# A change to a kernel

A Trainium2 kernel in raw Bass. Each change is traced through the code before it is run; then its result is given, and at the end why.

## The inputs

From the reference program:

~~~python
kernel_name = 'mk_lm_tower_d2_tok_ids1024_r4_f5b028'
~~~

The reference program's inputs, by name, type and shape:

~~~text
x: int32 [4, 512]
L0_tok_weight: float32 [50257, 256]
L0_attn_W_qkva: float32 [768, 256]
L0_attn_gamma: float32 [256]
L0_ffn_q_node_w: float32 [15, 256]
L0_ffn_q_node_b: float32 [15]
L0_ffn_q_w1: float32 [16, 256, 64]
L0_ffn_q_b1: float32 [16, 64]
L0_ffn_q_w2: float32 [16, 64, 256]
L0_ffn_q_b2: float32 [16, 256]
L0_ffn_k_node_w: float32 [15, 256]
L0_ffn_k_node_b: float32 [15]
L0_ffn_k_w1: float32 [16, 256, 64]
L0_ffn_k_b1: float32 [16, 64]
L0_ffn_k_w2: float32 [16, 64, 256]
L0_ffn_k_b2: float32 [16, 256]
L0_ffn_v_node_w: float32 [15, 256]
L0_ffn_v_node_b: float32 [15]
L0_ffn_v_w1: float32 [16, 256, 64]
L0_ffn_v_b1: float32 [16, 64]
L0_ffn_v_w2: float32 [16, 64, 256]
L0_ffn_v_b2: float32 [16, 256]
L1_attn_adaptive_scale: float32 [16]
L1_attn_Wq: float32 [1024, 256]
L1_attn_bq: float32 [1024]
L1_attn_Wk: float32 [1024, 256]
L1_attn_bk: float32 [1024]
L1_attn_Wv: float32 [1024, 256]
L1_attn_bv: float32 [1024]
L1_attn_Wo: float32 [256, 1024]
L1_attn_bo: float32 [256]
L1_attn_gamma: float32 [256]
L1_attn_beta: float32 [256]
L1_ffn_w_gate: float32 [704, 256]
L1_ffn_w_up: float32 [704, 256]
L1_ffn_w_down: float32 [256, 704]
~~~

## The kernel

This version passes the check below. Parts that the changes do not touch are left out, as marked.

~~~python
from contextlib import ExitStack
import concourse.bass as bass
from concourse import mybir
F32 = mybir.dt.float32
F32R = mybir.dt.float32r
U32 = mybir.dt.uint32
I32 = mybir.dt.int32
ALU = mybir.AluOpType
ACT = mybir.ActivationFunctionType
AX = mybir.AxisListType
P = 128
NSEQ, SEQ, D = 4, 512, 256
NBLK = SEQ // P
KD = D // P
SPLIT = 2
E1 = 3 * D
LEAVES, LEAFW, DEPTH = 16, 64, 4
# ... lines 18 to 20 left out
TREE = 32
RT = 3 * TREE
NNODE = 48
FAR = 2.0 ** 120
HEADS, HDIM = 16, 64
PAIRS = HEADS // 2
QUARTERS = 4
UNITS = HEADS * NBLK
FF = 704
FPB = 16
# ... lines 31 to 39 stand in the diff
NCH3 = 8 * 1024 // CH
LN_EPS = 1e-5
class Banks:
    def __init__(self, filled, emptied):
        self.filled_sem, self.emptied_sem = filled, emptied
        self.before = [0] * 8
    def layer(self, order, times=NSEQ):
        if hasattr(self, "place"):
            self.before = [n + self.times * k for n, k in zip(self.before, self.per)]
        self.times = times
        self.place, self.per = {}, [0] * 8
        for what, bank in order:
            assert what not in self.place
            self.place[what] = (bank, self.per[bank])
            self.per[bank] += 1
        return BankLayer(self, dict(self.place), list(self.per), list(self.before))
class BankLayer:
    def __init__(self, banks, place, per, before):
        self.banks, self.place, self.per, self.before = banks, place, per, before
    def count(self, what, b, more):
        bank, n = self.place[what]
        return b * self.per[bank] + (self.before[bank] + n + more)
    def room(self, what, b):
        return self.banks.emptied_sem[self.place[what][0]], self.count(what, b, 1)
    def filled(self, what, b):
        return self.banks.filled_sem[self.place[what][0]], self.count(what, b, 1)
    def emptied(self, what, b):
        return self.banks.emptied_sem[self.place[what][0]], self.count(what, b, 2)
    def fill(self, what):
        return self.banks.filled_sem[self.place[what][0]]
    def empty(self, what):
        return self.banks.emptied_sem[self.place[what][0]]
class Steps:
    def __init__(self, sem):
        self.sem, self.base = sem, 0
    def start(self, b, per):
        self.b, self.per, self.n = b, per, 0
# ... lines 77 to 79 left out
    def link(self, eng, ins):
        self.n += 1
        ins.then_inc(self.sem, 1)
        eng.wait_ge(self.sem, self.b * self.per + (self.base + self.n))
# ... lines 84 to 109 left out
        piece = [("norm", u - norm)] if norm <= u < norm + 11 else []
# ... lines 111 to 118 left out
def build(nc, ids, table, w1qkva, gamma1, node_w, node_b, w2raw, route, b1, b2, w3raw, bq, bk, bv,
          ascale_row, ascale_part, bo, gamma3, beta3, w_gate, w_up, w_down, ident_in, out):
    with ExitStack() as ctx:
        def region(name, cols, dt):
            return ctx.enter_context(nc.sbuf_tensor(name, [P, cols], dt))
        def sem(name):
            return ctx.enter_context(nc.semaphore(name))
        opnd = region("operands", 41472, F32R)
        data = region("data", 10240, F32)
        small = region("small", 600, F32)
        idx = region("token_ids", NSEQ * NBLK, I32)
        def cut(tensor, at, *shape):
            n = 1
            for s in shape:
                n *= s
            ap = tensor[:, at:at + n]
            names = "abcd"[:len(shape)]
            if len(shape) == 1:
                return ap
            return ap.rearrange(f"p ({' '.join(names)}) -> p {' '.join(names)}",
                                **{c: s for c, s in zip(names[1:], shape[1:])})
        def f32(ap):
            return ap.bitcast(F32)
        h = cut(data, 0, NSEQ * NBLK, D)
        xn = cut(data, 4096, NBLK, D)
        A0 = 5120
        raw = cut(data, A0 + 2048, 3, CH)
        gate = cut(data, A0, KD, SEQ)
# ... lines 147 to 149 left out
        xT = cut(opnd, 24576, SPLIT, KD, SEQ)
# ... lines 151 to 168 left out
        p3 = cut(data, A0, 2, SEQ)
        pn3 = cut(data, A0 + 1024, 2, SEQ)
        att = cut(data, A0 + 2048, SEQ)
        att_lo = cut(data, A0 + 2560, SEQ)
        rawl = cut(data, A0, 4, CH)
        xnext = cut(data, A0 + 3840, NBLK, D)
        h_after = cut(data, 0, NSEQ * NBLK + NBLK, D)
        rows3 = cut(data, A0 + 3072, 3, D)
        wgu = cut(opnd, 0, SPLIT, KD, 2 * FF)
# ... lines 178 to 190 stand in the diff
        var_e = small[:, 160:164]
        rstd = small[:, 164:168]
        sdev = small[:, 168:172]
        coef = small[:, 172:176]
        neg_half = small[:, 176:180]
        pos_half = small[:, 180:184]
        gam1 = small[:, 184:186]
# ... lines 198 to 210 left out
        bank = [ctx.enter_context(nc.psum_tensor(f"bank{k}", [P, 512], F32)) for k in range(8)]
        banks = Banks([sem(f"bank_filled{k}") for k in range(8)], [sem(f"bank_emptied{k}") for k in range(8)])
# ... lines 213 to 216 left out
        order = [(("xT", k), k) for k in range(KD)] + [("node", 2), ("selT", 3), ("takT", 4)]
# ... lines 218 to 224 left out
        L3first = banks.layer([(s, {"xT": 4, "Q": 5, "K": 2, "V": 3, "S": 0}[s[0]] + (s[-1] if s[0] in ("xT", "V", "S") else 0))
                               for s in FIRST3], 1)
        order = []
        for s in PE_STEPS3:
            if s[0] == "PV":
                if s[1] % 2 == 0:
                    order.append((("PV", s[1] // 2), 4))
            elif s[0] == "O":
                if s[1] == PAIRS - 1:
                    order.append((("O", s[2]), 6 + s[2]))
# ... lines 235 to 245 stand in the diff
        w1_in = sem("w1_in")
        route_in = sem("route_in")
        route_lo_moved = sem("route_lo_moved")
        raw_in = [sem(f"raw_in{s}") for s in range(4)]
        raw_hi = sem("raw_hi")
        raw_lo = sem("raw_lo")
# ... lines 252 to 254 left out
        var_ready = sem("var_ready")
        rstd_ready = sem("rstd_ready")
# ... lines 257 to 271 left out
        pn_ready = sem("pn_ready")
        att_shift = sem("att_shift")
        att_ready = sem("att_ready")
        att_hi = sem("att_hi")
        at_ready = sem("at_ready")
        w3_prepared_q = sem("w3_prepared_q")
        w3_hi = sem("w3_hi")
# ... lines 279 to 312 stand in the diff
                m = 0 if kind == "gate" else FF
                return [([(q[:, (n - n0) * D + k * P:(n - n0) * D + (k + 1) * P], (n - n0) * P, P)
                          for n in range(n0, n1)],
                         [(P, 0, (n1 - n0) * P, lambda s, k=k: wgu[:, s, k, m + n0 * P:m + n1 * P])])
                        for k in range(KD)]
            if kind == "tails":
                return [([(q[:, k * P:(k + 1) * P], 0, P)],
                         [(P, m * FTAIL, FTAIL, lambda s, k=k, m=m: wgu[:, s, k, m * FF + 5 * P:(m + 1) * FF])
                          for m in range(2)]) for k in range(KD)]
            cols = slice(part * P, (part + 1) * P)
            return [([(q[:, c * P:c * P + (P if c < FK - 1 else FTAIL)], c % 3 * P, P if c < FK - 1 else FTAIL)
                      for c in range(3 * t, 3 * t + 3)],
                     [(P, c % 3 * P, P, lambda s, c=c: wdn[:, s, c, cols]) if c < FK - 1 else
                      (FTAIL, c % 3 * P, P, lambda s, c=c: wdn[0:FTAIL, s, c, cols])
                      for c in range(3 * t, 3 * t + 3)]) for t in range(2)]
        def w2_flat(part):
# ... lines 329 to 334 stand in the diff
            for rows, c0, c1 in ((P, 0, 3),) if t == 0 else ((P, 3, 5), (FTAIL, 5, 6)):
                yield (hqT[0:rows, part, c0:c1, :],
                       bank[6 + t][0:rows, (c0 - 3 * t) * P:(c1 - 3 * t) * P].rearrange("p (c q) -> p c q", q=P))
        def tree_out(act, f, b):
            for o in range(KD if f < 2 else NBLK):
                act.wait_ge(*L2.filled(("tree", f, o), b))
                if f < 2:
                    act.activation((qT, kT)[f][:, 0, o, :], bank[o][:, :], ACT.Copy,
                                   scale=D ** -0.5 if f == 0 else 1.0).then_inc(tree_hi, 1)
# ... lines 344 to 346 left out
        def _(sp):
            sp.dma_start(idx[:, :], ids).then_inc(ids_in, 16)
            sp.dma_start(raw.rearrange("p a b -> p (a b)"), w1qkva).then_inc(w1_in, 16)
            sp.wait_ge(setup_done, 3)
            for dst, src in ((ident, ident_in), (gam1, gamma1), (nodew[:, :, 0:3 * NODES], node_w),
# ... lines 352 to 354 left out
                sp.dma_start(dst, src).then_inc(consts_in, 16)
            for f in range(3):
                rows = TREE * f
                sp.dma_start(scan.rearrange("p a b -> p (a b)")[0:RT, :], route[f]).then_inc(route_in, 16)
                sp.wait_ge(route_in, 16 * (3 * f + 1))
# ... lines 360 to 362 left out
                sp.wait_ge(route_split, f + 1)
                row = TREE * f + LEAVES + 1
                sp.dma_start(f32(route_w[row:row + 1, f, :]), f32(route_lo[row:row + 1, :])).then_inc(route_lo_moved, 16)
                sp.wait_ge(route_lo_moved, 16 * (f + 1))
            sp.dma_start(cut(data, A0, 3, D)[0:RT], b2).then_inc(consts_in, 16)
            sp.wait_ge(w1_ready, 2)
            with sp.Fori(0, NSEQ) as b:
                for k in range(6):
                    sp.wait_ge(raw_lo, b * 6 + k + 1)
                    sp.dma_start(raw[:, k % 3, :], w2raw[:, bass.ds(b * (6 * CH) + k * CH, CH)]
                                 ).then_inc(raw_in[k % 3], 16)
            for k in range(NCH3):
                if k < 4:
                    sp.wait_ge(*L2.emptied(("PV", 3), NSEQ - 1))
                    if k == 0:
                        sp.wait_ge(*L2.emptied(("PV", 2), NSEQ - 1))
                else:
                    sp.wait_ge(w3_prepared, k - 4 + 1)
# ... lines 381 to 395 stand in the diff
        @block.gpsimd
        def _(pool):
            pool.memset(neg_half, -0.5).then_inc(setup_done, 1)
            pool.memset(pos_half, 0.5).then_inc(setup_done, 1)
            pool.wait_ge(ids_in, 16)
            pool.wait_ge(setup_done, 3)
            def root(b, dst, src, exponent):
                return pool.tensor_tensor(dst, src, exponent, ALU.pow)
# ... lines 404 to 407 left out
            with pool.Fori(0, NSEQ) as b:
                pool.wait_ge(var_ready, b + 1)
                root(b, sdev, mv[:, :, 1], pos_half)
                root(b, rstd, var_e, neg_half).then_inc(rstd_ready, 1)
                for k in range(6):
                    pool.wait_ge(raw_hi, b * 6 + k + 1)
                    at = bass.ds(b * 6 * CH + k * CH, CH)
                    pool.tensor_tensor(w2_flat(1)[:, at], raw[:, k % 3, :], f32(w2_flat(0)[:, at]),
                                       ALU.subtract).then_inc(raw_lo, 1)
            with pool.Fori(0, NSEQ) as b:
                pool.wait_ge(var_ready, b + (NSEQ + 1))
                root(b, rstd, var_e, neg_half).then_inc(rstd_ready, 1)
            pool.wait_ge(var_ready, 2 * NSEQ + 1)
            root(0, rstd, var_e, neg_half).then_inc(rstd_ready, 1)
            def weights(u, b):
                pool.wait_ge(rinv_ready, b * UNITS + (u + 1))
                if u >= 2:
                    pool.wait_ge(*L3.filled(("T", u - 2), b))
                pool.sem_inc(pool_step, 1)
                pool.tensor_scalar(pn3[:, u % 2, :], p3[:, u % 2, :], rinv[:, u % 4:u % 4 + 1], 1.0,
                                   ALU.mult, ALU.mult).then_inc(pn_ready, 1)
            weights(0, 0)
            weights(1, 0)
            with pool.Fori(0, NSEQ) as b:
                for s_ in POOL_STEPS3:
                    if s_[0] == "S":
                        weights(s_[1], b)
                    elif s_[0] == "root":
                        pool.wait_ge(var_ready, b * 2 + (2 * NSEQ + 2))
                        root(b, rstd, var_e, neg_half).then_inc(rstd_ready, 1)
                    elif s_[1] < NBLK:
                        pool.tensor_tensor(xn[:, s_[1], :], xnext[:, s_[1], :], rows3[:, 0, :], ALU.add)
                    else:
                        hb = h[:, bass.ds(b * NBLK + (s_[1] - NBLK), 1), :].rearrange("p a d -> p (a d)")
# ... lines 442 to 450 stand in the diff
                pe.matmul(dst, stat(0), mov(0), start=start, stop=False, **kw)
                pe.matmul(dst, stat(0), mov(1), start=False, stop=False, **kw)
                return pe.matmul(dst, stat(1), mov(0), start=False, stop=stop, **kw)
            def turn_x(L, b, ready, base, per=NBLK):
                for k in range(KD):
                    pe.wait_ge(*L.room(("xT", k), b))
                for i in range(NBLK):
                    if i % (NBLK // per) == 0:
                        pe.wait_ge(ready, b * per + (base + i // (NBLK // per) + 1))
                    for k in range(KD):
                        mm = pe.transpose(bank[L.place[("xT", k)][0]][:, i * P:(i + 1) * P],
                                          xn[:, i, k * P:(k + 1) * P], ident)
                        if i == NBLK - 1:
                            mm.then_inc(L.fill(("xT", k)), 1)
            pe.wait_ge(consts_in, 16 * 10)
            pe.wait_ge(w1_ready, 2)
            with pe.Fori(0, NSEQ) as b:
                turn_x(L1, b, xn_ready, 0)
                for k in range(KD):
                    pe.wait_ge(*L1.emptied(("xT", k), b))
                for c in range(KD):
                    for what, e in (("a", 2 * KD + c), ("kv", KD + c), ("q", c)):
                        pe.wait_ge(*L1.room((what, c), b))
                        dst = bank[L1.place[(what, c)][0]]
                        for k in range(KD):
                            mm = product(dst[:, :], lambda s: w1[:, s, k, e * P:(e + 1) * P],
# ... lines 477 to 480 left out
                for c in range(KD):
                    pe.wait_ge(*L1.emptied(("q", c), b))
                    for i in range(NBLK):
                        mm = pe.transpose(bank[i // 2][:, i % 2 * D + c * P:i % 2 * D + (c + 1) * P],
# ... lines 485 to 584 left out
            def step3(s_, L, b, first):
# ... lines 586 to 627 left out
                elif what == "T":
# ... lines 629 to 631 left out
                    for kb in range(NBLK):
                        mm = pe.transpose(bank[2 + u % 2][:, kb * P:(kb + 1) * P],
                                          pn3[:, u % 2, kb * P:(kb + 1) * P], ident)
                    mm.then_inc(L.fill(s_), 1)
                elif what == "PV":
# ... lines 637 to 642 left out
                    pe.wait_ge(*L.emptied(("T", 2 * s_[1] + 1), b))
                    for kb in range(NBLK):
                        for s in range(SPLIT):
                            mm = pe.matmul(bank[4][:, half * D:(half + 1) * D],
                                           vs[:, head // 4 % 2, kb, head % 4, :], pT3[:, half, s, kb, :],
                                           start=(kb == 0 and s == 0), stop=(kb == NBLK - 1 and s == 1))
                    if half == 1:
                        mm.then_inc(L.fill(("PV", head)), 1)
                elif what == "O":
                    _, pair, t = s_
                    if pair == 0:
                        pe.wait_ge(*L.room(("O", t), b))
                    pe.wait_ge(at_ready, b * PAIRS + pair + 1)
                    for i in (2 * t, 2 * t + 1):
                        mm = product(bank[6 + i // 2][:, i % 2 * D:(i % 2 + 1) * D],
# ... lines 658 to 660 left out
                        if pair == PAIRS - 1 and i % 2:
                            mm.then_inc(L.fill(("O", i // 2)), 1)
            for s_ in FIRST3:
                step3(s_, L3first, 0, True)
            with pe.Fori(0, NSEQ) as b:
                for s_ in PE_STEPS3:
# ... lines 667 to 674 stand in the diff
                        mm = pe.transpose(bank[n_banks % 2][0:rows, at:at + P], src, ident)
# ... lines 676 to 703 stand in the diff
                    for t in range(2):
                        pe.wait_ge(*L4.emptied(("hT", i, t), b))
                    for c in range(FK):
                        rows = P if c < FK - 1 else FTAIL
# ... lines 708 to 719 stand in the diff
                act.wait_ge(*L.filled(("xT", k), b))
                src = bank[L.place[("xT", k)][0]][:, :]
                if scale is None:
                    ins = act.activation(xT[:, 0, k, :], src, ACT.Copy)
                else:
                    ins = act.activation(xT[:, 0, k, :], src, ACT.Identity, scale=scale[:, k:k + 1])
                ins.then_inc(xhi_ready, 1)
            def x_hi(L, b, base, scale=None):
                for k in range(KD):
                    x_hi_part(L, b, base, k, scale)
# ... lines 730 to 733 left out
            with act.Fori(0, NSEQ) as b:
                x_hi(L1, b, 0, gam1)
                for c in range(KD):
                    act.wait_ge(*L1.filled(("a", c), b))
                    act.activation(gate[:, c, :], bank[L1.place[("a", c)][0]][:, :], ACT.Sigmoid
                                   ).then_inc(L1.empty(("a", c)), 1)
# ... lines 740 to 768 left out
            def hi3(s_, L, b, first):
# ... lines 770 to 777 left out
                elif what == "V":
                    _, quarter, t = s_
# ... lines 780 to 790 left out
                elif what == "T":
                    u = s_[1]
                    act.wait_ge(*L.filled(s_, b))
# ... lines 794 to 796 left out
                elif what == "PV":
                    head = s_[1] // 2
                    act.wait_ge(*L.filled(("PV", head), b))
                    act.activation(att_lo[0:HDIM, :], bank[4][HDIM:P, :], ACT.Identity,
                                   bias=bvs[HDIM:P, head:head + 1]).then_inc(att_shift, 1)
                elif what == "pair":
                        head = 2 * s_[1] + 1
                        act.wait_ge(*L.emptied(("PV", head), b))
# ... lines 805 to 810 left out
                act.activation(w3_flat(0)[:, k * CH:(k + 1) * CH], rawl[:, k % 4, :], ACT.Copy
                               ).then_inc(w3_hi, 1)
            for s_ in FIRST3:
                hi3(s_, L3first, 0, True)
            with act.Fori(0, NSEQ) as b:
                for s_ in ACT_STEPS3:
# ... lines 817 to 853 stand in the diff
            def link(ins):
                steps.link(dve, ins)
            for k in range(8):
                dve.sem_inc(banks.emptied_sem[k], 1)
            dve.sem_inc(raw_lo, 3)
            def moments(src):
                for i in range(NBLK):
                    ins = dve.bn_stats(stats[:, i, :], src(i))
                link(ins)
                dve.memset(var_e, 0.0)
                for i in range(NBLK):
                    ins = dve.bn_aggr(mv[:, i, :], stats[:, i, :])
                link(ins)
                dve.tensor_scalar(var_e, mv[:, :, 1], LN_EPS, None, ALU.add).then_inc(var_ready, 1)
            def h_at(b, i, n=1):
                ap = h[:, bass.ds(b * NBLK + i, n), :]
                return ap.rearrange("p a d -> p (a d)")
            def normalize(b, mult, done):
                for i in range(NBLK):
                    dve.tensor_scalar(xn[:, i, :], h_at(b, i), mv[:, i, 0:1], mult[:, i:i + 1],
                                      ALU.subtract, ALU.mult).then_inc(done, 1)
            def x_lo_part(L, b, base, k, scale=None):
                dve.wait_ge(*L.filled(("xT", k), b))
                dve.wait_ge(xhi_ready, b * KD + (base + k + 1))
                src = bank[L.place[("xT", k)][0]][:, :]
                if scale is None:
                    ins = dve.tensor_tensor(xT[:, 1, k, :], src, f32(xT[:, 0, k, :]), ALU.subtract)
                else:
                    ins = dve.scalar_tensor_tensor(xT[:, 1, k, :], src, scale[:, k:k + 1],
                                                   f32(xT[:, 0, k, :]), ALU.mult, ALU.subtract)
                ins.then_inc(L.empty(("xT", k)), 1)
            def x_lo(L, b, base, scale=None):
                for k in range(KD):
                    x_lo_part(L, b, base, k, scale)
# ... lines 888 to 1050 left out
            def lo3(s_, L, b, first):
# ... lines 1052 to 1102 left out
                elif what == "PV":
# ... lines 1104 to 1106 left out
                    rows = slice(head % 2 * HDIM, (head % 2 + 1) * HDIM)
# ... lines 1108 to 1118 left out
            for i in range(NBLK):
                dve.tensor_scalar(xnext[:, i, :], h[:, i, :], mv[:, i, 0:1], rstd[:, i:i + 1],
                                  ALU.subtract, ALU.mult).then_inc(xn_ready, 1)
            for s_ in FIRST3 + [("recip", 0), ("recip", 1)]:
                lo3(s_, L3first, 0, True)
            with dve.Fori(0, NSEQ) as b:
# ... lines 1125 to 1127 left out
                for t in range(2):
                    dve.wait_ge(*L3.filled(("O", t), b))
                    x2 = xn[:, 2 * t:2 * t + 2, :].rearrange("p a d -> p (a d)")
                    dve.tensor_tensor(x2, bank[6 + t][:, :], x2, ALU.add).then_inc(L3.empty(("O", t)), 1)
                for t in range(2):
                    dve.wait_ge(*L3.emptied(("O", t), b))
                moments(lambda i: xn[:, i, :])
                for i in range(NBLK):
                    ins = dve.scalar_tensor_tensor(xn[:, i, :], xn[:, i, :], mv[:, i, 0:1], rows3[:, 1, :],
                                                   ALU.subtract, ALU.mult)
                link(ins)
                dve.wait_ge(rstd_ready, b * 2 + (2 * NSEQ + 3))
                for i in range(NBLK):
                    ins = dve.scalar_tensor_tensor(h_at(b, i), xn[:, i, :], rstd[:, i:i + 1], h_at(b, i),
                                                   ALU.mult, ALU.add)
# ... lines 1143 to 1223 stand in the diff
           L0_ffn_k_w2, L0_ffn_k_b2, L0_ffn_v_node_w, L0_ffn_v_node_b, L0_ffn_v_w1, L0_ffn_v_b1, L0_ffn_v_w2,
           L0_ffn_v_b2, L1_attn_adaptive_scale, L1_attn_Wq, L1_attn_bq, L1_attn_Wk, L1_attn_bk, L1_attn_Wv,
           L1_attn_bv, L1_attn_Wo, L1_attn_bo, L1_attn_gamma, L1_attn_beta, L1_ffn_w_gate, L1_ffn_w_up,
           L1_ffn_w_down):
    import numpy as np
    import concourse.bacc as bacc
    from concourse.bass_utils import run_bass_kernel_spmd
# ... lines 1231 to 1249 left out
    scale = np.asarray(L1_attn_adaptive_scale)
# ... lines 1251 to 1285 left out
~~~

## The check

Each version is built for the chip and then run in the instruction-level simulator with its race detector on. The run must end, and the outputs must be finite and agree with the reference within bounds. A version can fail by a data race, a semaphore race, a deadlock, NaN or inf, wrong values, a read of memory that it has not written, or a refusal by the build. The simulator fills memory that was never written with NaN and refuses most reads of bytes that still belong to an earlier tile.

## Change 1, to the kernel above

~~~diff
--- before.py
+++ after.py
@@ -31,9 +31,8 @@
 NFB = FF // FPB
 FK = (FF + P - 1) // P
 FTAIL = FF - (FK - 1) * P
-GRID_HALF = 0.75 * 2.0 ** 23
-GRID_ONE = 1.5 * 2.0 ** 23
-GRID_TWO = 3.0 * 2.0 ** 23
+EXPONENT = 0x7F800000
+ROUND = 1.5 * 2.0 ** 22
 BELOW = 1.0 - 2.0 ** -23
 CH = 512
 NCH2 = 3 * 4 * 1024 // CH
@@ -178,13 +177,13 @@
         wdn = cut(opnd, 5632, SPLIT, FK, D)
         hqT = cut(opnd, 8704, SPLIT, FK, P)
         FW = 768
+        w4first = region("first_weights", 2 * D, F32)
         q_x = data[:, A0:A0 + FW]
-        q_a = data[:, A0 + FW:A0 + 2 * FW]
-        q_b = data[:, A0 + 2 * FW:A0 + 3 * FW]
-        q_c = cut(data, A0 + 3 * FW, 2, FW)
-        silu = data[:, A0 + 5 * FW:A0 + 5 * FW + FF]
-        q_max = data[:, A0 + 4544:A0 + 4544 + FW // FPB]
-        q_inv = data[:, A0 + 4592:A0 + 4592 + FW // FPB]
+        silu = data[:, A0 + FW:A0 + 2 * FW]
+        q_a = cut(data, A0 + 2 * FW, 2, FW)
+        q_m = cut(data, A0 + 4 * FW, 2, FW)
+        q_scale = cut(data, A0 + 6 * FW, 2, FW // FPB)
+        q_inv = data[:, A0 + 6 * FW + 96:A0 + 6 * FW + 96 + FW // FPB]
         ident = small[:, 0:128]
         stats = cut(small, 128, NBLK, 6)
         mv = cut(small, 152, NBLK, 2)
@@ -235,11 +234,19 @@
             else:
                 order.append((s, {"S": s[1] % 2, "T": 2 + s[1] % 2}.get(s[0], 5)))
         L3 = banks.layer(order)
-        order = [(("xT", k), k) for k in range(KD)]
+        def gate_up_fills(i):
+            return [((what, i, t), 2 + 2 * m + t) for m, what in enumerate(("gate", "up")) for t in range(2)]
+        turn_fills = [(("xT", k), k) for k in range(KD)]
+        L4first = banks.layer(turn_fills + gate_up_fills(0), 1)
+        order = []
         for i in range(NBLK):
-            order += [(("gate", i, t), 2 + t) for t in range(2)] + [(("up", i, t), 4 + t) for t in range(2)]
+            order += gate_up_fills(i + 1) if i < NBLK - 1 else turn_fills
             order += [(("hT", i, t), 6 + t) for t in range(2)] + [(("down", i), i % 2)]
+        order += gate_up_fills(NBLK)
         L4 = banks.layer(order)
+        def up0_emptied(b):
+            sem_, n = L4.room(("up", 1, 1), b)
+            return sem_, n
         ids_in = sem("ids_in")
         consts_in = sem("consts_in")
         rows_gathered = sem("rows_gathered")
@@ -279,34 +286,38 @@
         coef_ready = sem("coef_ready")
         h3_done = sem("h3_done")
         w4_in = sem("w4_in")
-        w4_abs = sem("w4_abs")
-        w4_quantized = sem("w4_quantized")
+        divided = sem("divided")
+        rounded = sem("rounded")
+        quantized = sem("quantized")
         w4_turned = sem("w4_turned")
         w4_hi = sem("w4_hi")
         w4_split = sem("w4_split")
-        to_abs = sem("to_abs")
-        abs_ready = sem("abs_ready")
-        xq_ready = sem("xq_ready")
-        hq_ready = sem("hq_ready")
         hT_hi = sem("hT_hi")
         stored = sem("stored")
         block = ctx.enter_context(nc.Block())
         out_rows = out.rearrange("b (i p) d -> p (b i) d", p=P)
-        W4_JOBS = [("gate", (0, 3)), ("gate", (3, 5)), ("up", (0, 3)), ("up", (3, 5)), ("tails", None),
+        W4_JOBS = [("gate", (3, 5)), ("gate", (0, 3)), ("up", (0, 3)), ("up", (3, 5)), ("tails", None),
                    ("down", 0), ("down", 1)]
         def w4_width(kind, part):
             return {"tails": D, "down": FF}.get(kind) or (part[1] - part[0]) * D
-        def w4_loads(kind, part):
+        def w4_piece(n):
+            return (w4first if n == 0 else (silu, q_x)[n % 2])[:, 0:w4_width(*W4_JOBS[n])]
+        def w4_loads(n):
+            kind, part = W4_JOBS[n]
             if kind in ("gate", "up"):
                 n0, n1 = part
                 w = w_gate if kind == "gate" else w_up
-                return [(q_x[:, 0:(n1 - n0) * D].rearrange("p (n k) -> p n k", k=D),
+                return [(w4_piece(n).rearrange("p (n k) -> p n k", k=D),
                          w[n0 * P:n1 * P, :].rearrange("(n p) k -> p n k", p=P))]
             if kind == "tails":
-                return [(q_x[0:FTAIL, 0:D], w_gate[5 * P:FF, :]), (q_x[FTAIL:P, 0:D], w_up[5 * P:FF, :])]
-            return [(q_x[:, 0:FF], w_down[part * P:(part + 1) * P, :])]
-        def w4_loaded(n):
-            return sum(2 if kind == "tails" else 1 for kind, _ in W4_JOBS[:n + 1])
+                return [(w4_piece(n)[0:FTAIL, :], w_gate[5 * P:FF, :]), (w4_piece(n)[FTAIL:P, :], w_up[5 * P:FF, :])]
+            return [(w4_piece(n), w_down[part * P:(part + 1) * P, :])]
+        JOBS4 = [("h", 0), ("h", 1), ("x", 0), ("h", 2), ("x", 1), ("h", 3)]
+        FIRST4 = len(W4_JOBS) + 2
+        def job4(what, i, b, first=False):
+            return len(W4_JOBS) + i if first else b * len(JOBS4) + (FIRST4 + JOBS4.index((what, i)))
+        def slot4(what, i, first=False):
+            return (len(W4_JOBS) + i) % 2 if first else JOBS4.index((what, i)) % 2
         def w4_turns(kind, part, q):
             if kind in ("gate", "up"):
                 n0, n1 = part
@@ -329,6 +340,10 @@
             return cut(opnd, W2 + part * 3 * 4 * 1024, 3 * 4 * 1024)
         def w3_flat(part):
             return cut(opnd, part * 8 * 1024, 8 * 1024)
+        def blocks(ap):
+            return ap.rearrange("p (m k) -> p m k", k=FPB)
+        def wide(ap):
+            return ap.rearrange("p (m a) -> p m a", a=1).to_broadcast([P, ap.shape[1], FPB])
         def x_half(t):
             return xn[:, 2 * t:2 * t + 2, :].rearrange("p a d -> p (a d)")
         def h_parts(part, t):
@@ -381,15 +396,15 @@
                 sp.dma_start(rawl[:, k % 4, :], w3raw[k]).then_inc(raw_in[k % 4], 16)
             for k, src in enumerate((bo, gamma3, beta3)):
                 sp.dma_start(rows3[:, k, :], src.to_broadcast([P, D])).then_inc(rows3_in, 16)
-            sp.wait_ge(h3_done, NSEQ)
-            for n, (kind, part) in enumerate(W4_JOBS):
-                if n:
-                    sp.wait_ge(w4_quantized, n)
-                for dst, src in w4_loads(kind, part):
+            for n in range(len(W4_JOBS)):
+                if n == 1:
+                    sp.wait_ge(h3_done, NSEQ)
+                if n > 2:
+                    sp.wait_ge(divided, n - 1)
+                for dst, src in w4_loads(n):
                     sp.dma_start(dst, src).then_inc(w4_in, 16)
             with sp.Fori(0, NSEQ) as b:
-                sp.wait_ge(*L4.emptied(("down", 2), b))
-                sp.wait_ge(*L4.emptied(("down", 3), b))
+                sp.wait_ge(*L4.emptied(("down", NBLK - 1), b))
                 sp.dma_start(out_rows[:, bass.ds(b * NBLK, NBLK), :], h[:, bass.ds(b * NBLK, NBLK), :]
                              ).then_inc(stored, 16)
             sp.wait_ge(stored, 16 * NSEQ)
@@ -442,9 +457,25 @@
                         pool.tensor_tensor(hb, hb, rows3[:, 2, :], ALU.add)
                 pool.wait_ge(var_ready, b * 2 + (2 * NSEQ + 3))
                 root(b, rstd, var_e, neg_half).then_inc(rstd_ready, 1)
+            def finish(job, slot, n, dst=None):
+                a = q_a[:, slot, 0:n]
+                pool.wait_ge(divided, job + 1)
+                pool.tensor_tensor(a, a, q_m[:, slot, 0:n], ALU.subtract).then_inc(rounded, 1)
+                pool.wait_ge(rounded, job + 1)
+                pool.tensor_tensor(blocks(a if dst is None else dst), blocks(a), wide(q_scale[:, slot, 0:n // FPB]),
+                                   ALU.mult).then_inc(quantized, 1)
+            pool.wait_ge(var_ready, 4 * NSEQ + 2)
+            root(0, rstd, var_e, neg_half).then_inc(rstd_ready, 1)
+            for n, job in enumerate(W4_JOBS):
+                finish(n, n % 2, w4_width(*job))
+            for t in range(2):
+                finish(job4("x", t, 0, True), slot4("x", t, True), 2 * D, x_half(t))
             with pool.Fori(0, NSEQ) as b:
-                pool.wait_ge(var_ready, b + (4 * NSEQ + 2))
-                root(b, rstd, var_e, neg_half).then_inc(rstd_ready, 1)
+                for what, i in JOBS4:
+                    finish(job4(what, i, b), slot4(what, i), *((FF,) if what == "h" else (2 * D, x_half(i))))
+                    if (what, i) == ("h", 0):
+                        pool.wait_ge(var_ready, b + (4 * NSEQ + 3))
+                        root(b, rstd, var_e, neg_half).then_inc(rstd_ready, 1)
         @block.tensor
         def _(pe):
             def product(dst, stat, mov, start, stop, **kw):
@@ -667,8 +698,8 @@
                     step3(s_, L3, b, False)
             n_banks = 0
             for n, (kind, part) in enumerate(W4_JOBS):
-                pe.wait_ge(w4_quantized, n + 1)
-                for turns, _ in w4_turns(kind, part, q_c[:, 0, :]):
+                pe.wait_ge(quantized, n + 1)
+                for turns, _ in w4_turns(kind, part, q_a[:, n % 2, :]):
                     if n_banks >= 2:
                         pe.wait_ge(w4_split, n_banks - 1)
                     for src, at, rows in turns:
@@ -676,28 +707,40 @@
                     mm.then_inc(w4_turned, 1)
                     n_banks += 1
             pe.wait_ge(w4_split, n_banks)
+            def turn_x4(L, b, first=False):
+                for k in range(KD):
+                    pe.wait_ge(*L.room(("xT", k), b))
+                for t in range(2):
+                    pe.wait_ge(quantized, job4("x", t, b, first) + 1)
+                    for i in (2 * t, 2 * t + 1):
+                        for k in range(KD):
+                            mm = pe.transpose(bank[k][:, i * P:(i + 1) * P], xn[:, i, k * P:(k + 1) * P], ident)
+                            if i == NBLK - 1:
+                                mm.then_inc(L.fill(("xT", k)), 1)
+            def gate_up(L, i, b):
+                if i % NBLK == 0:
+                    for k in range(KD):
+                        pe.wait_ge(*L.emptied(("xT", k), b))
+                cols = slice(i % NBLK * P, (i % NBLK + 1) * P)
+                for m, what in enumerate(("gate", "up")):
+                    for t in range(2):
+                        pe.wait_ge(*L.room((what, i, t), b))
+                        lo = m * FF + t * (FF // 2)
+                        for k in range(KD):
+                            mm = product(bank[2 + 2 * m + t][:, 0:FF // 2], lambda s: xT[:, s, k, cols],
+                                         lambda s: wgu[:, s, k, lo:lo + FF // 2], k == 0, k == KD - 1)
+                        mm.then_inc(L.fill((what, i, t)), 1)
+            turn_x4(L4first, 0, True)
+            gate_up(L4first, 0, 0)
             with pe.Fori(0, NSEQ) as b:
-                turn_x(L4, b, xq_ready, 0, 2)
-                for k in range(KD):
-                    pe.wait_ge(*L4.emptied(("xT", k), b))
-                def gate_up(i):
-                    for m, what in enumerate(("gate", "up")):
-                        for t in range(2):
-                            pe.wait_ge(*L4.room((what, i, t), b))
-                            lo = m * FF + t * (FF // 2)
-                            for k in range(KD):
-                                mm = product(bank[2 + 2 * m + t][:, 0:FF // 2],
-                                             lambda s: xT[:, s, k, i * P:(i + 1) * P],
-                                             lambda s: wgu[:, s, k, lo:lo + FF // 2], k == 0, k == KD - 1)
-                            mm.then_inc(L4.fill((what, i, t)), 1)
                 def turn_h(i):
-                    pe.wait_ge(hq_ready, b * NBLK + i + 1)
+                    pe.wait_ge(quantized, job4("h", i, b) + 1)
                     for t in range(2):
                         pe.wait_ge(*L4.room(("hT", i, t), b))
                         for c in range(3 * t, 3 * t + 3):
                             rows = P if c < FK - 1 else FTAIL
                             mm = pe.transpose(bank[6 + t][0:rows, c % 3 * P:c % 3 * P + P],
-                                              q_c[:, i % 2, c * P:c * P + rows], ident)
+                                              q_a[:, slot4("h", i), c * P:c * P + rows], ident)
                         mm.then_inc(L4.fill(("hT", i, t)), 1)
                 def down(i):
                     pe.wait_ge(*L4.room(("down", i), b))
@@ -708,12 +751,14 @@
                         mm = product(bank[i % 2][:, 0:D], lambda s: hqT[0:rows, s, c, :],
                                      lambda s: wdn[0:rows, s, c, :], c == 0, c == FK - 1)
                     mm.then_inc(L4.fill(("down", i)), 1)
-                gate_up(0)
                 for i in range(NBLK):
-                    if i + 1 < NBLK:
-                        gate_up(i + 1)
+                    if i < NBLK - 1:
+                        gate_up(L4, i + 1, b)
+                    else:
+                        turn_x4(L4, b)
                     turn_h(i)
                     down(i)
+                gate_up(L4, NBLK, b)
         @block.scalar
         def _(act):
             def x_hi_part(L, b, base, k, scale=None):
@@ -817,37 +862,33 @@
                     hi3(s_, L3, b, False)
             n_banks = 0
             for n, (kind, part) in enumerate(W4_JOBS):
-                act.wait_ge(w4_in, 16 * w4_loaded(n))
-                if n:
-                    act.wait_ge(w4_quantized, n)
-                w = w4_width(kind, part)
-                act.activation(q_a[:, 0:w], q_x[:, 0:w], ACT.Abs).then_inc(w4_abs, 1)
-                for _, parts in w4_turns(kind, part, q_c[:, 0, :]):
+                for _, parts in w4_turns(kind, part, q_a[:, n % 2, :]):
                     act.wait_ge(w4_turned, n_banks + 1)
                     for rows, at, cols, dst in parts:
                         ins = act.activation(dst(0), bank[n_banks % 2][0:rows, at:at + cols], ACT.Copy)
                     ins.then_inc(w4_hi, 1)
                     n_banks += 1
+            def gates(L, i, b):
+                for t in range(2):
+                    act.wait_ge(*L.filled(("gate", i, t), b))
+                    act.activation(silu[:, t * (FF // 2):(t + 1) * (FF // 2)], bank[2 + t][:, 0:FF // 2],
+                                   ACT.Silu).then_inc(L.empty(("gate", i, t)), 1)
+            x_hi(L4first, 0, (3 * NSEQ + 1) * KD)
+            gates(L4first, 0, 0)
             with act.Fori(0, NSEQ) as b:
-                def magnitude(src):
-                    act.activation(q_a[:, 0:src.shape[1]], src, ACT.Abs).then_inc(abs_ready, 1)
-                act.wait_ge(to_abs, b + 1)
-                magnitude(x_half(0))
-                act.wait_ge(xq_ready, b * 2 + 1)
-                magnitude(x_half(1))
-                x_hi(L4, b, (3 * NSEQ + 1) * KD)
                 for i in range(NBLK):
-                    for t in range(2):
-                        act.wait_ge(*L4.filled(("gate", i, t), b))
-                        act.activation(silu[:, t * (FF // 2):(t + 1) * (FF // 2)], bank[2 + t][:, 0:FF // 2],
-                                       ACT.Silu).then_inc(L4.empty(("gate", i, t)), 1)
-                    act.wait_ge(*L4.emptied(("up", i, 1), b))
-                    magnitude(q_x[:, 0:FF])
+                    if i < NBLK - 1:
+                        act.wait_ge(*(L4.emptied(("up", i, 1), b) if i else up0_emptied(b)))
+                        gates(L4, i + 1, b)
+                    else:
+                        x_hi(L4, b, (3 * NSEQ + 2) * KD)
                     for t in range(2):
                         act.wait_ge(*L4.filled(("hT", i, t), b))
                         for dst, src in h_parts(0, t):
                             ins = act.activation(dst, src, ACT.Copy)
                         ins.then_inc(hT_hi, 1)
+                act.wait_ge(*L4.emptied(("up", NBLK - 1, 1), b))
+                gates(L4, NBLK, b)
         @block.vector
         def _(dve):
             steps = Steps(dve_step)
@@ -1143,81 +1184,112 @@
                 ins.then_inc(h3_done, 1)
                 steps.end()
             dve.wait_ge(h3_done, NSEQ)
-            def quantize(x, n, out_, b_, magnitude_ready):
-                nb = n // FPB
-                amax, inv, a, c = q_max[:, 0:nb], q_inv[:, 0:nb], q_a[:, 0:n], b_[:, 0:n]
-                mid = q_b[:, 0:n]
-                def blocks(ap):
-                    return ap.rearrange("p (m k) -> p m k", k=FPB)
-                def wide(ap):
-                    return ap.rearrange("p (m a) -> p m a", a=1).to_broadcast([P, nb, FPB])
-                link(dve.tensor_reduce(amax, blocks(x), AX.X, ALU.max, apply_absolute_value=True))
-                link(dve.tensor_scalar(amax, amax, 1.0 / 6.0, 1e-12, ALU.mult, ALU.max))
-                link(dve.reciprocal(inv, amax))
-                link(dve.tensor_scalar(inv, inv, BELOW, None, ALU.mult))
-                dve.wait_ge(*magnitude_ready)
-                link(dve.tensor_tensor(blocks(a), blocks(a), wide(inv), ALU.mult))
-                dve.tensor_scalar(mid, a, 2.0, 4.0, ALU.max, ALU.min)
-                link(dve.tensor_scalar(c, a, 2.0, GRID_HALF, ALU.min, ALU.add))
-                link(dve.tensor_scalar(mid, mid, GRID_ONE, GRID_ONE, ALU.add, ALU.subtract))
-                link(dve.scalar_tensor_tensor(c, c, GRID_HALF, mid, ALU.subtract, ALU.add))
-                link(dve.tensor_scalar(mid, a, 4.0, GRID_TWO, ALU.max, ALU.add))
-                link(dve.scalar_tensor_tensor(c, mid, GRID_TWO + 6.0, c, ALU.subtract, ALU.add))
-                link(dve.tensor_tensor(blocks(c), blocks(c), wide(amax), ALU.mult))
-                return dve.scalar_tensor_tensor(out_[:, 0:n].bitcast(U32), x.bitcast(U32), 0x80000000,
-                                                c.bitcast(U32), ALU.bitwise_and, ALU.bitwise_or)
-            QLINKS = 11
-            n_banks = 0
-            steps.start(0, QLINKS * len(W4_JOBS))
-            for n, (kind, part) in enumerate(W4_JOBS):
-                dve.wait_ge(w4_in, 16 * w4_loaded(n))
-                w = w4_width(kind, part)
-                quantize(q_x[:, 0:w], w, q_c[:, 0, :], q_c[:, 1, :], (w4_abs, n + 1)).then_inc(w4_quantized, 1)
-                for _, parts in w4_turns(kind, part, q_c[:, 0, :]):
-                    dve.wait_ge(w4_hi, n_banks + 1)
-                    for rows, at, cols, dst in parts:
-                        ins = dve.tensor_tensor(dst(1), bank[n_banks % 2][0:rows, at:at + cols], f32(dst(0)),
-                                                ALU.subtract)
-                    ins.then_inc(w4_split, 1)
-                    n_banks += 1
+            def quantize(x, n, slot):
+                scale, inv = q_scale[:, slot, 0:n // FPB], q_inv[:, 0:n // FPB]
+                a, m = q_a[:, slot, 0:n], q_m[:, slot, 0:n]
+                link(dve.tensor_reduce(scale, blocks(x), AX.X, ALU.max, apply_absolute_value=True))
+                link(dve.tensor_scalar(scale, scale, 1.0 / 6.0, 1e-12, ALU.mult, ALU.max))
+                link(dve.reciprocal(inv, scale))
+                link(dve.scalar_tensor_tensor(blocks(a), blocks(x), BELOW, wide(inv), ALU.mult, ALU.mult))
+                link(dve.tensor_scalar(m.bitcast(U32), a.bitcast(U32), EXPONENT, None, ALU.bitwise_and))
+                link(dve.tensor_scalar(m, m, 1.0, ROUND, ALU.max, ALU.mult))
+                dve.tensor_tensor(a, a, m, ALU.add).then_inc(divided, 1)
+            QLINKS = 6
+            def norm_part(b, part, first=False):
+                def block_of(i):
+                    if first:
+                        return h[:, i, :]
+                    return h_after[:, bass.ds(b * NBLK + (NBLK + i), 1), :].rearrange("p a d -> p (a d)")
+                if part < 2:
+                    for i in (2 * part, 2 * part + 1):
+                        ins = dve.bn_stats(stats[:, i, :], block_of(i))
+                    if part == 1:
+                        link(ins)
+                        dve.memset(var_e, 0.0)
+                        for i in range(NBLK):
+                            ins = dve.bn_aggr(mv[:, i, :], stats[:, i, :])
+                        link(ins)
+                        dve.tensor_scalar(var_e, mv[:, :, 1], LN_EPS, None, ALU.add).then_inc(var_ready, 1)
+                else:
+                    dve.wait_ge(rstd_ready, 4 * NSEQ + 2 if first else b + (4 * NSEQ + 3))
+                    for i in range(NBLK):
+                        ins = dve.tensor_scalar(xn[:, i, :], block_of(i), mv[:, i, 0:1], rstd[:, i:i + 1],
+                                                ALU.subtract, ALU.mult)
+                    link(ins)
+            def hidden(L, i, b):
+                for t in range(2):
+                    cols = slice(t * (FF // 2), (t + 1) * (FF // 2))
+                    dve.wait_ge(*L.filled(("up", i, t), b))
+                    dve.wait_ge(*L.emptied(("gate", i, t), b))
+                    ins = dve.tensor_tensor(q_x[:, cols], bank[4 + t][:, 0:FF // 2], silu[:, cols], ALU.mult)
+                    ins.then_inc(L.empty(("up", i, t)), 1)
+            steps.start(0, 3 + QLINKS * (len(W4_JOBS) + 2))
+            norm_part(0, 0, True)
+            norm_part(0, 1, True)
+            pieces = [piece for n, (kind, part) in enumerate(W4_JOBS)
+                      for piece in [(n, parts) for _, parts in w4_turns(kind, part, q_a[:, n % 2, :])]]
+            def split_weights(n):
+                for k, (job, parts) in enumerate(pieces):
+                    if job == n:
+                        dve.wait_ge(w4_hi, k + 1)
+                        for rows, at, cols, dst in parts:
+                            ins = dve.tensor_tensor(dst(1), bank[k % 2][0:rows, at:at + cols], f32(dst(0)),
+                                                    ALU.subtract)
+                        ins.then_inc(w4_split, 1)
+            for n, job in enumerate(W4_JOBS):
+                if n >= 2:
+                    split_weights(n - 2)
+                dve.wait_ge(w4_in, 16 * sum(len(w4_loads(k)) for k in range(n + 1)))
+                quantize(w4_piece(n), w4_width(*job), n % 2)
+            norm_part(0, 2, True)
+            for t in range(2):
+                split_weights(len(W4_JOBS) - 2 + t)
+                quantize(x_half(t), 2 * D, slot4("x", t, True))
             steps.end()
+            x_lo(L4first, 0, (3 * NSEQ + 1) * KD)
+            hidden(L4first, 0, 0)
             with dve.Fori(0, NSEQ) as b:
-                steps.start(b, 2 + (2 + NBLK) * QLINKS)
-                JOBS = 2 + NBLK
-                moments(lambda i: h_at(b, i))
-                dve.wait_ge(rstd_ready, b + (4 * NSEQ + 2))
-                for i in range(NBLK):
-                    ins = dve.tensor_scalar(xn[:, i, :], h_at(b, i), mv[:, i, 0:1], rstd[:, i:i + 1],
-                                            ALU.subtract, ALU.mult)
-                ins.then_inc(to_abs, 1)
-                dve.wait_ge(to_abs, b + 1)
-                for t in range(2):
-                    quantize(x_half(t), 2 * D, x_half(t), q_c[:, 1, :], (abs_ready, b * JOBS + t + 1)
-                             ).then_inc(xq_ready, 1)
-                x_lo(L4, b, (3 * NSEQ + 1) * KD)
-                def add_down(i):
-                    dve.wait_ge(*L4.filled(("down", i), b))
-                    dve.tensor_tensor(h_at(b, i), bank[i % 2][:, 0:D], h_at(b, i), ALU.add
-                                      ).then_inc(L4.empty(("down", i)), 1)
-                for i in range(NBLK):
-                    for t in range(2):
-                        cols = slice(t * (FF // 2), (t + 1) * (FF // 2))
-                        dve.wait_ge(*L4.filled(("up", i, t), b))
-                        dve.wait_ge(*L4.emptied(("gate", i, t), b))
-                        dve.tensor_tensor(q_x[:, cols], bank[4 + t][:, 0:FF // 2], silu[:, cols], ALU.mult
-                                          ).then_inc(L4.empty(("up", i, t)), 1)
-                    dve.wait_ge(*L4.emptied(("up", i, 1), b))
-                    quantize(q_x[:, 0:FF], FF, q_c[:, i % 2, :], q_c[:, i % 2, :],
-                             (abs_ready, b * JOBS + (3 + i))).then_inc(hq_ready, 1)
+                steps.start(b, 3 + len(JOBS4) * QLINKS)
+                def hidden_quantized(i):
+                    dve.wait_ge(*(L4.emptied(("up", i, 1), b) if i else up0_emptied(b)))
+                    quantize(q_x[:, 0:FF], FF, slot4("h", i))
+                def tokens_quantized(t):
+                    if t:
+                        dve.wait_ge(quantized, job4("x", 0, b) + 1)
+                    quantize(x_half(t), 2 * D, slot4("x", t))
+                def hidden_split(i):
                     for t in range(2):
                         dve.wait_ge(*L4.filled(("hT", i, t), b))
                         dve.wait_ge(hT_hi, b * (2 * NBLK) + (2 * i + t + 1))
                         for (dst, src), (hi, _) in zip(h_parts(1, t), h_parts(0, t)):
                             ins = dve.tensor_tensor(dst, src, f32(hi), ALU.subtract)
                         ins.then_inc(L4.empty(("hT", i, t)), 1)
-                    if i:
-                        add_down(i - 1)
-                add_down(NBLK - 1)
+                def add_down(i):
+                    dve.wait_ge(*L4.filled(("down", i), b))
+                    dve.tensor_tensor(h_at(b, i), bank[i % 2][:, 0:D], h_at(b, i), ALU.add
+                                      ).then_inc(L4.empty(("down", i)), 1)
+                hidden_quantized(0)
+                norm_part(b, 0)
+                norm_part(b, 1)
+                hidden(L4, 1, b)
+                hidden_split(0)
+                hidden_quantized(1)
+                norm_part(b, 2)
+                add_down(0)
+                hidden(L4, 2, b)
+                hidden_split(1)
+                tokens_quantized(0)
+                hidden_quantized(2)
+                add_down(1)
+                hidden(L4, 3, b)
+                tokens_quantized(1)
+                hidden_split(2)
+                hidden_quantized(3)
+                add_down(2)
+                x_lo(L4, b, (3 * NSEQ + 2) * KD)
+                hidden_split(3)
+                add_down(3)
+                hidden(L4, NBLK, b)
                 steps.end()
 def kernel(x, L0_tok_weight, L0_attn_W_qkva, L0_attn_gamma, L0_ffn_q_node_w, L0_ffn_q_node_b, L0_ffn_q_w1,
            L0_ffn_q_b1, L0_ffn_q_w2, L0_ffn_q_b2, L0_ffn_k_node_w, L0_ffn_k_node_b, L0_ffn_k_w1, L0_ffn_k_b1,
~~~

### Trace

1. The diff, hunk by hunk.
 - Constants: `EXPONENT` and `ROUND` replace the three grid constants.
 - Buffers: new region `w4first` (512 fp32). `q_x`, `silu`, `q_a[2]`, `q_m[2]`, `q_scale[2]` and `q_inv` lie from A0 on.
 - Banks: `L4first` and a rotated `L4`; gate 2-3, up 4-5, hT 6-7, xT and down 0-1.
 - Semaphores: `divided`, `rounded` and `quantized` replace the abs and quantized set.
 - Weight loads: three buffers (`w4first`, `silu`, `q_x`), still one semaphore `w4_in`.
 - SP: load 0 before `h3_done`; loads 1 and 2 after it; load n>2 after `divided >= n-1`; the store waits for down 3 only.
 - Pool: `finish` subtracts and scales.
 - PE, ACT, DVE: reordered so that the next sequence's norm and tokens run inside the current trip.

2. Space. Printed regions: 41472·4 = 165888, 10240·4 = 40960, 600·4 = 2400, token ids 64, `w4first` 2048. The sum is 211360 bytes against about 208 KiB, so about 1,500 remain. Inside `data`, `q_inv` ends at A0+4608+96+48 = A0+4752 = 9872, below 10240. Lines 147-149, 151-168 and 198-210 are left out; the printed regions fit.

3. Does the rounding keep the grid? `m` is the power of two of |a|, at least 1, times 1.5·2^22. Adding `a` rounds to 0.5 for |a|<2, 1 for 2..4 and 2 from 4 up, signed. The old magnitude grids had the same steps: 0.75·2^23 equals 1.5·2^22. `BELOW` now multiplies x instead of the reciprocal, an ulp-level change. Zero gives max(0, 1), so `m` is finite.

4. Are operands legal? Pool's `a`, `q_m`, `q_scale` and `xn` are all SBUF. The bitwise and runs on U32 views. PE transposes fp32 `q_a`, as it did fp32 `q_c`. The wide operand is a stride-0 read of [P, n/16]. Nothing here puts PSUM on Pool.

5. Do slots collide? Weight job n uses n%2, and `split_weights(n - 2)` precedes `quantize` n. Its `w4_hi` wait means that PE has turned job n-2 and Pool has finished it. First tokens use slots 1 and 0; then h0 uses slot 0 again. `x_lo(L4first, ...)` waits for xT filled, which PE gives only after `quantized` of x1, so that reuse is closed. In the loop h0,h1,x0,h2,x1,h3 take 0,1,0,1,0,1. x0 follows `hidden_split(0)`, h2 follows `hidden_split(1)`, x1 waits `quantized, job4("x", 0, b) + 1`, and h3 follows `hidden_split(2)`. Across trips, h1 meets h3's slot after `hidden_split(3)`.

6. Do counts match? `job4` starts at 9 and adds 6 per trip; Pool's order equals DVE's. Links: 3+6·9 first, 3+6·6 per trip, as `steps.start` says. `var_ready` and `rstd_ready` use 18 first and b+19 after, continuing the old base of 18. `xhi_ready` bases move from (3·4+1)·2 to (3·4+2)·2.

7. Banks per trip: bank 0 takes down0, down2, xT0; bank 1 takes down1, xT1, down3. PE issues down0, down1, down2, turn_x4, turn_h(3), down3: the same order. turn_x4 needs down2 emptied, and `add_down(2)` precedes `x_lo` on DVE, so no cycle forms. `up0_emptied` is `room` of up 1, which equals the previous fill's emptied count, in trip 0 that of `L4first`.

8. Last trip: `h_after[b*4+4+i]` at b=3 is blocks 16..19, which is `xn`. It is in bounds, written, and its Pool and PE users are behind the previous `x_lo`. Its surplus results are not stored.

9. Does the store lose a wait? `add_down(2)` and `add_down(3)` are on VectorE, which the Trainium skill's tensor engine page calls strict FIFO. The wait on down 3's increment follows the earlier write in that queue. `silu` is rewritten by ACT only after the up bank of the previous block is emptied.

10. Now the loads and `w4_in`. Before, load n waited `w4_quantized, n`, and job n-1 had waited for all of load n-1; at most one job's loads were in flight. That serialising wait is removed. Which order remains between loads 0, 1 and 2? SP runs load 0 at once, then `sp.wait_ge(h3_done, NSEQ)`, load 1, and with `if n > 2` load 2 without a wait. Nothing on SP waits for `w4_in`.

11. Run it. DVE's job 0 waits 16, job 1 waits 32, job 2 waits 48. After `h3_done` = 4, loads 1 and 2 go out back to back. Load 0 is issued early, but no wait proves it landed. Loads 1 and 2 each add 16 single increments, so 32 can be reached as load 0's 16 + 10 of load 1 + 6 of load 2, while part of `q_x` is stale. Could SP queue order close it? The DMA page of the Trainium skill says completion is not FIFO per issuing engine, and that two DMAs in flight on one semaphore let a wait for 16·(k+1) pass early. Queue order therefore does not close it.

12. Does a later gate help? Load 3 waits `divided >= 2`, meaning job 1 has consumed its wait, yet load 2 may still be in flight, and job 2's wait for 48 then competes with load 3. The overlap persists: load n waits only for job n-2. The tails' pair is harmless among itself because both are counted, but load 5 overlaps it. By contrast `raw_in` has one semaphore per slot.

13. Weighing. Slots, banks, counts and values close on the printed lines. The fault met first is `w4_in`: the wait for 16 or 32 can be met by increments of different unordered DMAs. A data race on `q_x` is its consequence, but the semaphore itself is the first thing a detector would name. The forecast is a semaphore race; the remaining doubt is whether the simulator treats one queue's DMAs as ordered.

Verdict before the run: it fails with a semaphore race (chance of passing: 14 in 100).

### Result

The version failed with a semaphore race.

~~~text
SemaphoreRace: DVE (I-6891) waits for semaphore $157 w4_in >= 16, which can be met by SP (I-180) (incremented it to 16) and also by SP (I-183) (incremented it to 48): on hardware the wait may pass after either.
~~~

## Trying a fix

Steps 10 to 12 found it. DVE's job 0 wait, w4_in >= 16, counts SP's load 0 (I-180), yet SP's load (I-183) can take the count to 48 without waiting for load 0 or that wait. Each of the three buffers needs its own count, since its next load already follows its reader's wait through divided.

~~~diff
--- before.py
+++ after.py
@@ -286,5 +286,5 @@
         coef_ready = sem("coef_ready")
         h3_done = sem("h3_done")
-        w4_in = sem("w4_in")
+        w4_in = [sem(f"w4_in{s}") for s in range(3)]
         divided = sem("divided")
         rounded = sem("rounded")
@@ -301,4 +301,6 @@
         def w4_width(kind, part):
             return {"tails": D, "down": FF}.get(kind) or (part[1] - part[0]) * D
+        def w4_buffer(n):
+            return 0 if n == 0 else 1 + n % 2
         def w4_piece(n):
             return (w4first if n == 0 else (silu, q_x)[n % 2])[:, 0:w4_width(*W4_JOBS[n])]
@@ -403,5 +405,5 @@
                     sp.wait_ge(divided, n - 1)
                 for dst, src in w4_loads(n):
-                    sp.dma_start(dst, src).then_inc(w4_in, 16)
+                    sp.dma_start(dst, src).then_inc(w4_in[w4_buffer(n)], 16)
             with sp.Fori(0, NSEQ) as b:
                 sp.wait_ge(*L4.emptied(("down", NBLK - 1), b))
@@ -1240,5 +1242,6 @@
                 if n >= 2:
                     split_weights(n - 2)
-                dve.wait_ge(w4_in, 16 * sum(len(w4_loads(k)) for k in range(n + 1)))
+                dve.wait_ge(w4_in[w4_buffer(n)],
+                            16 * sum(len(w4_loads(k)) for k in range(n + 1) if w4_buffer(k) == w4_buffer(n)))
                 quantize(w4_piece(n), w4_width(*job), n % 2)
             norm_part(0, 2, True)
~~~

Job 0 alone uses the first semaphore, at 16. Jobs 2, 4 and 6 wait for 16, 48 and 64; jobs 1, 3 and 5 wait for 16, 32 and 48. Load n > 2 waits for divided >= n - 1, hence after job n - 2's wait on the same semaphore. Both tails loads are counted together. Two more semaphores are needed and no SBUF. The main doubt is a second fault in the reordered banks or slots that the early stop hid. Chance of passing: 80 in 100.

The patched version passed the check.

The pass confirms that three counts, one per buffer, remove the race on `w4_in`, and it shows no second fault behind it; the patched version was not run on a chip. The patch cures the fault. It adds no wait and keeps the change's overlap, at the price of two more semaphores. All its hunks serve this one fault.

## Why change 1 failed

In the kernel before, load n waited `w4_quantized, n`, and job n-1 had waited for its whole load, so only one job's loads were in flight.

The deciding rule stands on the Trainium skill's DMA page: each DMA engine adds its own increment, and two DMAs in flight on one semaphore can meet a wait early. The page reports stale data from this on trn2, so on a chip a job could read stale weights; this was not run.

The trace in hindsight. The forecast before the run was right, and for the real cause. Steps 10 and 11 decided it and hold. Recounted, the waits 16, 32 and 48, the 211360 bytes of the printed regions, the 3+54 and 3+36 links and the `xhi_ready` bases 26 and 28 hold as well.

Step 11 worked its example on the 32 wait; the message names the 16 wait, which step 13 included. Step 2 rested partly on left-out lines. The doubt at the end of step 13, whether the simulator orders one queue's DMAs, is settled: it does not here. Step 9's shortened store wait stays in the patched version, which passed.

To carry over. When a change lets a load be issued before the wait for an earlier load has passed, check whether both increment one semaphore. A load's increment that a wait does not count must be ordered after that wait, or after the increments that the wait counts; failing both, the wait must count all these loads together, or the loads need separate semaphores. Loads that every wait counts together, such as the tails' pair, may share one.
